# Enabling the 576-column overlapped attention plan beside the full-width plan, and rotating the softmax-denominator accumulators over three buffers

A Trainium2 kernel in raw Bass, reviewed for correctness before it was run.

## The reference

~~~python
import numpy as np
import jax
import jax.numpy as jnp
def _softmax(x, axis=-1):
    return jax.nn.softmax(x, axis=axis)
def _gelu(x):
    return jax.nn.gelu(x, approximate=True)
def _silu(x):
    return jax.nn.silu(x)
def _sigmoid(x):
    return jax.nn.sigmoid(x)
def _layernorm(x, axis=-1, eps=1e-05):
    m = jnp.mean(x, axis=axis, keepdims=True)
    v = jnp.var(x, axis=axis, keepdims=True)
    return (x - m) / jnp.sqrt(v + eps)
def _scatter_add(tgt, idx, src, axis=0):
    return tgt.at[idx].add(src)
def _segment_sum(src, seg, n):
    return jax.ops.segment_sum(src, seg, n)
kernel_name = 'mk_cond_resid_d1_seqx_r2_c37050'
def setup_inputs(seed: int=0):
    np.random.seed(seed)
    _w = jnp.asarray
    def _rec_inputs():
        import jax
        import jax.numpy as jnp
        _rk = jax.random.key(seed)
        x = 7.22e-05 + 1 * jax.random.normal(jax.random.fold_in(_rk, 1), (8, 512, 1024), jnp.float32)
        _lenS = 512 - jax.random.randint(jax.random.fold_in(_rk, 7), (8,), 0, max(1, 512 // 4) + 1, jnp.int32)
        _lenS2 = 512 - jax.random.randint(jax.random.fold_in(_rk, 8), (8,), 0, max(1, 512 // 4) + 1, jnp.int32)
        cond_2048 = jax.random.bernoulli(jax.random.fold_in(_rk, 11), 0.5063, (8, 1024)).astype(jnp.float32)
        return (x, cond_2048)
    x, cond_2048 = _rec_inputs()
    def _L0_cond_setup():
        import jax, jax.numpy as jnp
        import numpy as np
        NH = 8
        NEG = -1e+30
        key = jax.random.key(seed)
        k1, k2, k3, k4 = jax.random.split(key, 4)
        B, D, T = (4, 512, 1024)
        x = jax.random.normal(k1, (B, D, T), dtype=jnp.float32)
        mask = jax.random.randint(k2, (B, T), 0, 2).astype(jnp.float32)
        lim = float(np.sqrt(6.0 / (D + D)))
        Wq = jax.random.uniform(k3, (D, D), dtype=jnp.float32, minval=-lim, maxval=lim)
        Wo = jax.random.uniform(k4, (D, D), dtype=jnp.float32, minval=-lim, maxval=lim)
        return {'x': x, 'mask': mask, 'Wq': Wq, 'Wo': Wo}
    _L0_cond_all = _L0_cond_setup()
    _L0_cond_in = {k: v for k, v in _L0_cond_all.items() if k in ('Wq', 'Wo')}
    del _L0_cond_all
    return {'x': x, 'cond_2048': cond_2048, 'L0_cond_Wq': _L0_cond_in['Wq'], 'L0_cond_Wo': _L0_cond_in['Wo']}
def reference(x, cond_2048, L0_cond_Wq, L0_cond_Wo):
    import jax
    import jax.numpy as jnp
    def _L0_cond_ref(x, mask, Wq, Wo):
        import jax, jax.numpy as jnp
        import numpy as np
        NH = 8
        NEG = -1e+30
        B, D, T = x.shape
        dk = D // NH
        scale = 1.0 / jnp.sqrt(jnp.asarray(dk, x.dtype))
        xt = jnp.transpose(x, (0, 2, 1))
        q = xt @ Wq.T
        qh = q.reshape(B, T, NH, dk).transpose(0, 2, 1, 3)
        scores = scale * jnp.einsum('bhqd,bhkd->bhqk', qh, qh)
        cmask = mask[:, None, None, :]
        rmask = mask[:, None, :, None]
        logits = (scores * cmask + (1.0 - cmask) * NEG) * rmask
        attn = jax.nn.softmax(logits, axis=-1)
        ctx = jnp.einsum('bhqk,bhkd->bhqd', attn, qh)
        ctx = ctx.transpose(0, 2, 1, 3).reshape(B, T, D)
        out = ctx @ Wo.T
        return jnp.transpose(out, (0, 2, 1))
    x = x + _L0_cond_ref(x, cond_2048, L0_cond_Wq, L0_cond_Wo)
    return x
_drawn_inputs = setup_inputs
def setup_inputs(seed=0):
    import zlib
    import numpy as np
    out = dict(_drawn_inputs(seed))
    spreads = {}
    factors = {}
    for name, (base, spread) in spreads.items():
        noise = np.random.default_rng([zlib.crc32(name.encode()), seed]).standard_normal(out[name].shape)
        drawn = base * np.exp(spread * noise) if base else spread * noise
        out[name] = jnp.asarray(drawn.astype(out[name].dtype))
    for name, factor in factors.items():
        out[name] = (out[name] * factor).astype(out[name].dtype)
    return out
~~~

## The kernel before

This version passed the check below.

~~~python
from contextlib import ExitStack
import concourse.bass as bass
from concourse import mybir
F32 = mybir.dt.float32
F32R = mybir.dt.float32r
F16 = mybir.dt.float16
I32 = mybir.dt.int32
U32 = mybir.dt.uint32
ALU = mybir.AluOpType
ACT = mybir.ActivationFunctionType
AX = mybir.AxisListType
P = 128
NB, D, T, NH, DK = 8, 512, 1024, 8, 64
NT = T // P
NC = D // P
NP = NH // 2
SCALE = 1.0 / 8.0
NEG = -1e30
NARROW = 0
QS = 130
class Queues:
    def __init__(self, sems, counts=None):
        self.sems = sems
        self.counts = dict(counts or {})
        self.items = {e: [] for e in ("pe", "act", "dve", "pool", "sp")}
    def put(self, eng, waits, fn, sem=None, inc=1):
        mark = None
        if sem is not None:
            self.counts[sem] = self.counts.get(sem, 0) + inc
            mark = (sem, self.counts[sem])
        self.items[eng].append(([w for w in waits if w is not None], fn, sem, inc))
        return mark
    def run(self, eng, engine, met):
        for waits, fn, sem, inc in self.items[eng]:
            for name, value in waits:
                if met.get(name, 0) < value:
                    engine.wait_ge(self.sems[name], value)
                    met[name] = value
            ins = fn(engine)
            if sem is not None:
                ins.then_inc(self.sems[sem], inc)
SEMS = ["wq", "wo", "wn", "mk", "c_pool", "c_dve", "c_pe", "c_act",
        "place", "idx", "xsum", "xbar_mm", "xbar", "const_mm", "const", "xadj",
        "xt_mm", "xt_hi", "xt_lo", "q_mm", "v", "q_hi", "q_lo",
        "ta_mm", "a", "s_mm", "mx", "negm", "tb_mm", "b2", "e_mm", "exp", "acc", "pv", "den_mm",
        "off", "den", "num", "rd", "ctx", "ctx_hi", "ctx_lo", "y_mm", "y"]
SEMS += [f"ap{i}" for i in range(3)] + [f"b1{i}" for i in range(3)]
SEMS += [f"pl{i}" for i in range(NB)]
SEMS += [f"x{i}" for i in range(13)] + [f"o{i}" for i in range(13)]
def attention_kernel(nc: bass.Bass, xt: bass.AP, maskp: bass.AP, wqt: bass.AP, wot: bass.AP,
                     wqn: bass.AP, out: bass.AP, narrow: int = NARROW):
    with ExitStack() as ctx:
        def sb(name, shape, dt, stack=ctx):
            return stack.enter_context(nc.sbuf_tensor(name, shape, dt))
        sems = {n: ctx.enter_context(nc.semaphore("s_" + n)) for n in SEMS}
        G = [ctx.enter_context(nc.psum_tensor(f"G{i}", [P, 1024], F32)) for i in range(2)]
        E = [ctx.enter_context(nc.psum_tensor(f"E{i}", [P, 512], F32)) for i in range(2)]
        O = ctx.enter_context(nc.psum_tensor("O", [P, 1024], F32))
        ident = sb("ident", [P, P], F32)
        ones = sb("ones", [P, P], F32)
        place = sb("place", [P, NB, NT], I32)
        token = sb("token", [P, NB, NT], I32)
        order_d = nc.dram_tensor("order", (NB * T, 1), I32, kind="Internal").ap()
        row16 = sb("row16", [P, T], F16)
        keep = sb("keep", [P, NB, NT], F32)
        drop = sb("drop", [P, NB, NT], F32)
        flag = sb("flag", [P, 1], I32)
        live = sb("live", [1, NB], F32)
        idx = sb("idx", [P, NB, NT], I32)
        wq_h = sb("wq_h", [P, NC, D], F32R)
        wq_l = sb("wq_l", [P, NC, D], F32R)
        wo_h = sb("wo_h", [P, NC, D], F32R)
        wo_l = sb("wo_l", [P, NC, D], F32R)
        cm = sb("cm", [P, NC, D], F32)
        with ExitStack() as stage:
            wq_f = sb("wq_f", [P, NC, D], F32, stage)
            wo_f = sb("wo_f", [P, NC, D], F32, stage)
            wn_f = sb("wn_f", [P, NC, D], F32, stage)
            rowi = sb("rowi", [P, T], I32, stage)
            below = sb("below", [P, P], F16, stage)
            ones16 = sb("ones16", [P, P], F16, stage)
            iota_i = sb("iota_i", [P, 64], I32, stage)
            tval = sb("tval", [P, NB, NT], F32, stage)
            first = sb("first", [P, NB, NT], I32, stage)
            place2 = sb("place2", [P, NB, NT], I32, stage)
            m0 = sb("m0", [P, NB * NT], F32, stage)
            m = sb("m", [P, NB, NT], F32, stage)
            m16 = sb("m16", [P, NB * NT], F16, stage)
            base = sb("base", [P, NB, NT + 1], F32, stage)
            rank = sb("rank", [P, NB, NT], F32, stage)
            zpos = sb("zpos", [P, NB, NT], F32, stage)
            pos = sb("pos", [P, NB, NT], F32, stage)
            top = sb("top", [P, 1], F32, stage)
        q = Queues(sems)
        put = q.put
        k_mk = put("sp", [], lambda e: e.dma_start(m0[:, :], maskp), "mk", 16)
        k_wq = put("sp", [], lambda e: e.dma_start(wq_f[:, :, :], wqt.rearrange("(c p) o -> p c o", p=P)), "wq", 16)
        k_wo = put("sp", [], lambda e: e.dma_start(wo_f[:, :, :], wot.rearrange("(c p) o -> p c o", p=P)), "wo", 16)
        k_wn = put("sp", [], lambda e: e.dma_start(wn_f[:, :, :], wqn.rearrange("(c p) o -> p c o", p=P)), "wn", 16)
        put("pool", [], lambda e: e.iota(iota_i[:, :], pattern=[[0, NB], [P, NT]], base=0, channel_multiplier=1))
        k_iota = put("pool", [], lambda e: e.iota(rowi[:, :], pattern=[[1, T]], base=0, channel_multiplier=0),
                     "c_pool")
        put("pool", [], lambda e: e.iota(first[:, :, :], pattern=[[T, NB], [0, NT]], base=0, channel_multiplier=0))
        put("pool", [], lambda e: e.iota(token[:, :, :], pattern=[[T, NB], [P, NT]], base=0, channel_multiplier=1))
        put("pool", [], lambda e: e.memset(ident[:, :], 0.0))
        put("pool", [], lambda e: e.memset(below[:, :], 0.0))
        put("pool", [], lambda e: e.memset(ones[:, :], 1.0))
        k = put("pool", [], lambda e: e.memset(ones16[:, :], 1.0), "c_pool")
        put("pool", [k], lambda e: e.affine_select(out=ident[:, :], in_=ident[:, :], compare_op=ALU.not_equal,
                                                   fill=1.0, base=0, pattern=[[-1, P]], channel_multiplier=1))
        k_const = put("pool", [], lambda e: e.affine_select(
            out=below[:, :], in_=below[:, :], compare_op=ALU.is_ge, fill=1.0, base=0, pattern=[[-1, P]],
            channel_multiplier=1), "c_pool")
        def dve(waits, fn):
            return put("dve", waits, fn, "c_dve")
        k_row = dve([k_iota], lambda e: e.tensor_copy(row16[:, :], rowi[:, :]))
        dve([k_iota], lambda e: e.tensor_copy(tval[:, :, :], iota_i[:, :].rearrange("p (b t) -> p b t", b=NB)))
        dve([k_mk], lambda e: e.tensor_scalar(m[:, :, :].rearrange("p b t -> p (b t)"), m0[:, :], 0.0, None,
                                              ALU.not_equal))
        k_m = dve([k_mk], lambda e: e.tensor_scalar(m16[:, :], m0[:, :], 0.0, None, ALU.not_equal))
        put("pe", [k_m, k_const], lambda e: e.matmul(G[0][:, 0:64], below[:, :], m16[:, :], start=True, stop=True))
        k_pre = put("pe", [], lambda e: e.matmul(G[1][:, 0:64], ones16[:, :], m16[:, :], start=True, stop=True),
                    "c_pe")
        tot = G[1][:, 0:64].rearrange("p (b t) -> p b t", b=NB)
        k = dve([], lambda e: e.memset(base[:, :, 0:1], 0.0))
        for t in range(NT):
            k = dve([k, k_pre], lambda e, t=t: e.tensor_tensor(base[:, :, t + 1:t + 2], base[:, :, t:t + 1],
                                                               tot[:, :, t:t + 1], ALU.add))
        count = base[:, :, NT:NT + 1].to_broadcast([P, NB, NT])
        k_rank = dve([k], lambda e: e.tensor_tensor(rank[:, :, :], base[:, :, 0:NT],
                                                    G[0][:, 0:64].rearrange("p (b t) -> p b t", b=NB), ALU.add))
        k_keep = dve([], lambda e: e.tensor_tensor(keep[:, :, :], tval[:, :, :], count, ALU.is_lt))
        k_top = dve([], lambda e: e.reduce_max(top[:, :], base[:, :, NT:NT + 1], AX.XY))
        dve([], lambda e: e.tensor_scalar(live[:, :], base[0:1, :, NT], 1.0, None, ALU.max))
        dve([k_keep], lambda e: e.tensor_scalar(drop[:, :, :], keep[:, :, :], -1.0, 1.0, ALU.mult, ALU.add))
        k_flag = dve([k_top], lambda e: e.tensor_copy(flag[:, :], top[:, :]))
        k = dve([k_rank], lambda e: e.tensor_tensor(zpos[:, :, :], tval[:, :, :], rank[:, :, :], ALU.subtract))
        k = dve([k], lambda e: e.tensor_tensor(zpos[:, :, :], zpos[:, :, :], count, ALU.add))
        k = dve([k], lambda e: e.tensor_tensor(pos[:, :, :], rank[:, :, :], zpos[:, :, :], ALU.subtract))
        k = dve([k], lambda e: e.tensor_tensor(pos[:, :, :], pos[:, :, :], m[:, :, :], ALU.mult))
        k = dve([k], lambda e: e.tensor_tensor(place[:, :, :], pos[:, :, :], zpos[:, :, :], ALU.add))
        dve([k], lambda e: e.tensor_scalar(place2[:, :, :], place[:, :, :], 7, None, ALU.logical_shift_right))
        k = dve([k], lambda e: e.tensor_scalar(place[:, :, :], place[:, :, :], P - 1, 3, ALU.bitwise_and,
                                               ALU.logical_shift_left))
        k = dve([k], lambda e: e.tensor_tensor(place[:, :, :], place[:, :, :], place2[:, :, :], ALU.add))
        k_pos = dve([k, k_const], lambda e: e.tensor_tensor(place[:, :, :], place[:, :, :], first[:, :, :], ALU.add))
        ready = [k_pos, k_row, k_keep, k_flag, k_const, k_rank]
        plans = []
        if narrow:
            with ExitStack() as st:
                plans.append(plan(nc, sb, st, Queues(sems, q.counts), "n", narrow, True, locals()))
        with ExitStack() as st:
            plans.append(plan(nc, sb, st, Queues(sems, q.counts), "w", T, False, locals()))
        block = ctx.enter_context(nc.Block())
        def body(name):
            def run(e):
                met = {}
                q.run(name, e, met)
                for sem, value in ready:
                    if met.get(sem, 0) < value:
                        e.wait_ge(sems[sem], value)
                        met[sem] = value
                if len(plans) == 2:
                    n = e.value_load(flag[0:1, 0:1])
                    with e.If(n < narrow + 1):
                        plans[0].run(name, e, dict(met))
                    with e.Else():
                        plans[1].run(name, e, dict(met))
                else:
                    plans[0].run(name, e, dict(met))
            return run
        block.tensor(body("pe"))
        block.scalar(body("act"))
        block.vector(body("dve"))
        block.gpsimd(body("pool"))
        block.sync(body("sp"))
def interleave(main, side):
    out, s = [], 0
    for i, a in enumerate(main):
        out.append(a)
        upto = (i + 1) * len(side) // len(main)
        out += side[s:upto]
        s = upto
    return out + side[s:]
def plan(nc, sb, stack, q, tag, W, overlap, env):
    put = q.put
    G, E, O = env["G"], env["E"], env["O"]
    ident, ones, live, idx = env["ident"], env["ones"], env["live"], env["idx"]
    row16, keep, drop, place, token, order_d = (env[n] for n in ("row16", "keep", "drop", "place", "token", "order_d"))
    wq_h, wq_l, wo_h, wo_l, cm = env["wq_h"], env["wq_l"], env["wo_h"], env["wo_l"], env["cm"]
    xt, out, wq_f, wo_f, wn_f = (env[n] for n in ("xt", "out", "wq_f", "wo_f", "wn_f"))
    KT = -(-W // P)
    KW = KT * P
    HW = W // 2
    nA = 3 if overlap else 1
    nB2 = 2 if overlap else 1
    nV = 2 if overlap else 1
    nX = 13 if overlap else 8
    nP = 10 if overlap else 3
    def t(name, shape, dt):
        return sb(f"{tag}_{name}", shape, dt, stack)
    Pb = [t(f"P{i}", [P, W], F32) for i in range(nP)]
    ctx_h = t("ctx_h", [P, NP, KW], F32R)
    ctx_l = t("ctx_l", [P, NP, KW], F32R)
    V = [t(f"V{i}", [P, KT, D], F32) for i in range(nV)]
    xs = [t(f"xs{i}", [P, D], F32) for i in range(nX)]
    nT = 2 if overlap else 1
    xhs = [t(f"xh{i}", [P, NC, P], F32R) for i in range(nT)]
    xls = [t(f"xl{i}", [P, NC, P], F32R) for i in range(nT)]
    QT = t("QT", [P, KT, NH, QS], F32R)
    A = [t(f"A{i}", [P, KW], F32R) for i in range(nA)]
    Ap = [t(f"Ap{i}", [P, W], F32R) for i in range(nA)]
    B1 = [t(f"B1{i}", [DK + 2, KW], F32R) for i in range(nA)]
    B2 = [t(f"B2{i}", [DK + 2, W], F32R) for i in range(nB2)]
    acc = [t(f"acc{i}", [P, W], F32) for i in range(2)]
    rd = t("rd", [P, W], F32)
    cf = t("cf", [P, W], F32)
    const = t("const", [P, D], F32)
    xsum = t("xsum", [P, D], F32)
    xbar = t("xbar", [P, D], F32)
    mx = t("mx", [P, 2, NT], F32)
    off = t("off", [1, KW], F32)
    def halves(ps):
        return ps[:, :].rearrange("p (a n) -> p a n", a=2)[:, :, 0:HW]
    def halves_sb(t_):
        return t_[:, :].rearrange("p (a n) -> p a n", a=2)
    g_free = [None, None]
    g_next = [0]
    def g_take():
        i = g_next[0] % 2
        g_next[0] += 1
        return i
    e_free = [None, None]
    e_next = [0]
    p_free = [[None, None] for _ in range(nP)]
    p_next = [0]
    x_out = {}
    x_slot = {}
    k = {}
    for i in range(nA):
        k["b1row"] = put("dve", [], lambda e, i=i: e.memset(B1[i][DK:DK + 1, :].bitcast(F32), 1.0), "c_dve")
    k["e1"] = put("dve", [], lambda e: e.memset(QT[:, :, :, 2 * DK + 1].bitcast(F32), 1.0), "c_dve")
    def split_weights(src, hi, lo, key):
        kh = put("act", [key], lambda e: e.activation(hi[:, :, :], src[:, :, :], ACT.Copy), "c_act")
        return put("dve", [kh], lambda e: e.tensor_tensor(lo[:, :, :], src[:, :, :], hi[:, :, :].bitcast(F32),
                                                         ALU.subtract), "c_dve")
    def both_weights():
        ke = [None, None]
        for d in range(NC):
            for c in range(NC):
                kk = put("pe", [env["k_wn"], env["k_wo"], ke[d % 2]], lambda e, d=d, c=c: e.matmul(
                    O[:, 512 * (d % 2):512 * (d % 2) + 512], wn_f[:, c, d * P:(d + 1) * P], wo_f[:, c, :],
                    start=c == 0, stop=c == NC - 1), "c_pe" if c == NC - 1 else None)
            ke[d % 2] = k["cm"] = put("act", [kk], lambda e, d=d: e.activation(
                cm[:, d, :], O[:, 512 * (d % 2):512 * (d % 2) + 512], ACT.Copy), "c_act")
    def weights():
        k["wq"] = split_weights(wq_f, wq_h, wq_l, env["k_wq"])
        k["wo"] = split_weights(wo_f, wo_h, wo_l, env["k_wo"])
        both_weights()
        if KW > W:
            put("dve", [k["cm"]], lambda e: e.memset(ctx_h[:, :, W:KW].bitcast(F32), 0.0))
            k["pad"] = put("dve", [], lambda e: e.memset(ctx_l[:, :, W:KW].bitcast(F32), 0.0), "c_dve")
    def order(b):
        for tt in range(NT):
            kk = put("pool", [], lambda e, tt=tt: e.indirect_dma_start(
                out=order_d, out_offset=bass.IndirectOffsetOnAxis(ap=place[:, b, tt:tt + 1], axis=0),
                in_=token[:, b, tt:tt + 1], in_offset=None), f"pl{b}", 16)
        k["idx", b] = put("sp", [kk], lambda e: e.dma_start(
            idx[:, b, :], order_d[b * T:(b + 1) * T, 0:1].rearrange("(p t) o -> p (t o)", p=P)), "idx", 16)
    def slot_of(b, kt):
        if not overlap:
            return kt
        return (b % 2) * 5 + kt if kt < KT else 10 + kt - KT
    def gather(b):
        for kt in range(NT):
            s = slot_of(b, kt)
            k["x", b, kt] = put("pool", [k["idx", b], x_out.get(s)], lambda e, s=s, kt=kt: e.indirect_dma_start(
                out=xs[s][:, :], out_offset=None, in_=xt,
                in_offset=bass.IndirectOffsetOnAxis(ap=idx[:, b, kt:kt + 1], axis=0)), f"x{s}", 16)
    def off_row(b):
        k["off"] = put("dve", [k.get(("b1", b * NH - 1))], lambda e: e.tensor_scalar(
            off[:, :], row16[0:1, 0:KW], live[:, b:b + 1], NEG, ALU.is_ge, ALU.mult), "off")
    def mean(b, kt):
        before = k.get("xbar_mm") if kt == 1 else k["xsum"]
        first = xs[slot_of(b, 0)] if kt == 1 else xsum
        k["xsum"] = put("dve", [before, k["x", b, 0], k["x", b, kt]], lambda e: e.tensor_tensor(
            xsum[:, :], first[:, :], xs[slot_of(b, kt)][:, :], ALU.add), "xsum")
    def mean_column(b):
        g = g_take()
        for c in range(NC):
            kk = put("pe", [k["xsum"], g_free[g]] if c == 0 else [], lambda e, c=c: e.matmul(
                G[g][:, c * P:(c + 1) * P], xsum[:, c * P:(c + 1) * P], ones[:, :], start=True, stop=True),
                "xbar_mm" if c == NC - 1 else None)
        k["xbar_mm"] = kk
        k["xbar"] = g_free[g] = put("act", [kk, k.get("const_mm")], lambda e: e.activation(
            xbar[:, :], G[g][:, 0:D], ACT.Copy, scale=1.0 / T), "xbar")
    def const_row(b):
        g = g_take()
        for c in range(NC):
            kk = put("pe", [k["xbar"], k["cm"], g_free[g]] if c == 0 else [], lambda e, c=c: e.matmul(
                G[g][:, 0:D], xbar[:, c * P:(c + 1) * P], cm[:, c, :], start=c == 0, stop=c == NC - 1),
                "const_mm" if c == NC - 1 else None)
        k["const_mm"] = kk
        k["const"] = g_free[g] = put("act", [kk, k.get(("xadj", b - 1))], lambda e: e.activation(
            const[:, :], G[g][:, 0:D], ACT.Copy), "const")
    def adjust(b, kt):
        x = xs[slot_of(b, kt)]
        kk = put("dve", [k["const"], k["x", b, kt], k["xsum"], k.get(("xt_mm", b, kt))],
                 lambda e: e.scalar_tensor_tensor(
            out=x[:, :], in0=const[:, :], scalar=drop[:, b, kt:kt + 1], in1=x[:, :], op0=ALU.mult, op1=ALU.add),
            "xadj")
        k["xadj", b, kt] = k["xadj", b] = kk
        if kt >= KT:
            store(b, kt, kk)
    def store(b, kt, key):
        s = slot_of(b, kt)
        x_out[s] = put("pool", [key], lambda e: e.indirect_dma_start(
            out=out, out_offset=bass.IndirectOffsetOnAxis(ap=idx[:, b, kt:kt + 1], axis=0),
            in_=xs[s][:, :], in_offset=None), f"o{s}", 16)
    def x_tile(b, kt):
        g = g_take()
        x = xs[slot_of(b, kt)]
        for c in range(NC):
            kk = put("pe", [k["x", b, kt], g_free[g]] if c == 0 else [], lambda e, c=c: e.transpose(
                G[g][:, c * P:(c + 1) * P], x[:, c * P:(c + 1) * P], ident[:, :]),
                "xt_mm" if c == NC - 1 else None)
        k["xt_mm", b, kt] = kk
        xh, xl = xhs[kt % nT], xls[kt % nT]
        k_h = put("act", [kk, k.get(("q_mm", kt % nT))], lambda e: e.activation(
            xh[:, :, :], G[g][:, 0:D].rearrange("p (c n) -> p c n", c=NC), ACT.Copy), "xt_hi")
        k["xt_lo", b, kt] = g_free[g] = put("dve", [k_h], lambda e: e.tensor_tensor(
            xl[:, :, :], G[g][:, 0:D].rearrange("p (c n) -> p c n", c=NC), xh[:, :, :].bitcast(F32), ALU.subtract),
            "xt_lo")
    def q_tile(b, kt):
        g = g_take()
        n = 0
        xh, xl = xhs[kt % nT], xls[kt % nT]
        for c in range(NC):
            for xx, ww in ((xh, wq_h), (xl, wq_h), (xh, wq_l)):
                kk = put("pe", [k["xt_lo", b, kt], k["wq"], g_free[g]] if n == 0 else [], lambda e, c=c, xx=xx, ww=ww, n=n: e.matmul(
                    G[g][:, 0:D], xx[:, c, :], ww[:, c, :], start=n == 0, stop=n == 11),
                    "q_mm" if n == 11 else None)
                n += 1
        k["q_mm", kt % nT] = kk
        v = V[b % nV]
        k_v = put("act", [kk, k.get(("pv", b - nV))], lambda e: e.activation(
            v[:, kt, :], G[g][:, 0:D], ACT.Copy, scale=keep[:, b, kt:kt + 1]), "v")
        g_free[g] = k_v
        hi = QT[:, kt, :, DK:2 * DK]
        k_h = put("act", [k_v, k.get(("tb", b - 1, NH - 1))], lambda e: e.activation(
            hi, v[:, kt, :].rearrange("p (h n) -> p h n", h=NH), ACT.Copy), "q_hi")
        k["q", b] = put("dve", [k_h], lambda e: e.tensor_tensor(
            QT[:, kt, :, 0:DK], v[:, kt, :].rearrange("p (h n) -> p h n", h=NH), hi.bitcast(F32), ALU.subtract),
            "q_lo")
    def ta(b, h):
        n = b * NH + h
        i = n % nA
        g = g_take()
        for kt in range(KT):
            kk = put("pe", [k["q", b], g_free[g]] if kt == 0 else [], lambda e, kt=kt: e.transpose(
                G[g][:, kt * P:(kt + 1) * P], QT[:, kt, h, 0:P].bitcast(F32), ident[:, :]),
                "ta_mm" if kt == KT - 1 else None)
        k_a = put("act", [kk, k.get(("ex", n - nA))], lambda e: e.activation(A[i][:, :], G[g][:, 0:KW], ACT.Copy), "a")
        g_free[g] = k_a
        k["a", n] = k_a
        old = k.get(("ex", n - nA))
        put("sp", [k_a, old], lambda e: e.dma_start(Ap[i][0:DK, :].bitcast(F32), A[i][DK:P, 0:W].bitcast(F32)), f"ap{i}", 16)
        k["ap", n] = put("sp", [], lambda e: e.dma_start(Ap[i][DK:P, :].bitcast(F32), A[i][0:DK, 0:W].bitcast(F32)), f"ap{i}", 16)
        put("sp", [], lambda e: e.dma_start(B1[i][0:DK, :].bitcast(F32), A[i][DK:P, :].bitcast(F32)), f"b1{i}", 16)
        k["b1", n] = put("sp", [k["off"]], lambda e: e.dma_start(B1[i][DK + 1:DK + 2, :].bitcast(F32), off[:, :]),
                         f"b1{i}", 16)
    def mxu(b, h, kt):
        n = b * NH + h
        a = A[n % nA]
        g = g_take()
        for f in range(2):
            kk = put("pe", [k["a", n], g_free[g]] if f == 0 else [], lambda e, f=f: e.matmul(
                G[g][:, 512 * f:512 * f + HW], a[DK:P, kt * P:(kt + 1) * P], a[DK:P, f * HW:(f + 1) * HW],
                start=True, stop=True), "s_mm" if f == 1 else None)
        km = put("dve", [kk], lambda e: e.reduce_max(mx[:, n % 2, kt:kt + 1], halves(G[g]), AX.XY), "mx")
        g_free[g] = km
        if kt == KT - 1:
            k["negm", n] = put("dve", [km], lambda e: e.tensor_scalar(
                QT[:, :, h, 2 * DK:2 * DK + 1], mx[:, n % 2, 0:KT].rearrange("p (t o) -> p t o", o=1), -1.0, None,
                ALU.mult), "negm")
    def tb(b, h):
        n = b * NH + h
        g = g_take()
        for kt in range(KT):
            kk = put("pe", [k["negm", n], k["e1"], g_free[g]] if kt == 0 else [], lambda e, kt=kt: e.transpose(
                G[g][0:DK + 2, kt * P:(kt + 1) * P], QT[:, kt, h, DK:2 * DK + 2].bitcast(F32), ident[:, :]),
                "tb_mm" if kt == KT - 1 else None)
        k["tb", b, h] = kk
        k["b2", n] = put("act", [kk, k.get(("ex", n - nB2))], lambda e: e.activation(
            B2[n % nB2][:, :], G[g][0:DK + 2, 0:W], ACT.Copy), "b2")
        g_free[g] = k["b2", n]
    def exu(b, h, kt):
        n = b * NH + h
        i = n % nA
        s = p_next[0] % nP
        p_next[0] += 1
        for f in range(2):
            w = e_next[0] % 2
            e_next[0] += 1
            put("pe", [k["b2", n], k["b1", n], k["b1row"], e_free[w]], lambda e, f=f, w=w: e.matmul(
                E[w][:, 0:HW], B1[i][:, kt * P:(kt + 1) * P], B2[n % nB2][:, f * HW:(f + 1) * HW],
                start=True, stop=False))
            kk = put("pe", [k["ap", n]], lambda e, f=f, w=w: e.matmul(
                E[w][:, 0:HW], A[i][:, kt * P:(kt + 1) * P], Ap[i][:, f * HW:(f + 1) * HW],
                start=False, stop=True), "e_mm")
            k["ex", n] = kk
            ke = put("act", [kk, k["cm"], k["wq"], k["wo"]] + (p_free[s] if f == 0 else []), lambda e, f=f, w=w: e.activation(
                Pb[s][:, f * HW:(f + 1) * HW], E[w][:, 0:HW], ACT.Exp, scale=SCALE), "exp")
            e_free[w] = ke
        k["p", n, kt] = (s, ke)
        a = acc[h % 2]
        if kt == 0:
            p_free[s][0] = None
            return
        s0 = k["p", n, 0][0]
        before = k.get(("den_mm", n // 2 - 1)) if kt == 1 else k["acc", n]
        k["acc", n] = put("pool", [ke, before], lambda e: e.tensor_tensor(
            a[:, :], Pb[s][:, :], Pb[s0][:, :] if kt == 1 else a[:, :], ALU.add), "acc")
        if kt == 1:
            p_free[s0][0] = k["acc", n]
        p_free[s][0] = k["acc", n]
    def pvu(b, p, kt, heads):
        for f in range(2):
            for e_ in heads:
                n = b * NH + 2 * p + e_
                s, ke = k["p", n, kt]
                last = f == 1
                kk = put("pe", [ke, k.get(("num", b * NP + p - 1)) if kt == 0 else None],
                         lambda e, f=f, e_=e_, s=s: e.matmul(
                    O[DK * e_:DK * (e_ + 1), 512 * f:512 * f + HW], V[b % nV][:, kt, (2 * p + e_) * DK:(2 * p + e_ + 1) * DK],
                    Pb[s][:, f * HW:(f + 1) * HW], start=kt == 0, stop=kt == KT - 1), "pv" if last else None)
                if last:
                    p_free[s][1] = kk
        k["pv", b] = kk
    def divide(b, p):
        n = b * NP + p
        g = g_take()
        for f in range(2):
            for e_ in range(2):
                kk = put("pe", [k["acc", 2 * n], k["acc", 2 * n + 1], g_free[g]], lambda e, f=f, e_=e_: e.matmul(
                    G[g][DK * e_:DK * (e_ + 1), 512 * f:512 * f + HW], ones[:, 0:DK], acc[e_][:, f * HW:(f + 1) * HW],
                    start=True, stop=True), "den_mm" if f and e_ else None)
        k["den_mm", n] = kk
        k["den_g", n] = g
    def den_out(b, p):
        n = b * NP + p
        g, kk = k["den_g", n], k["den_mm", n]
        k["den"] = put("act", [kk, k.get("ctx")], lambda e: e.activation(halves_sb(rd), halves(G[g]), ACT.Copy), "den")
        g_free[g] = k["den"]
    def num_out(b, p):
        n = b * NP + p
        k["num", n] = put("act", [k["pv", b], k.get("ctx_lo")], lambda e: e.activation(
            halves_sb(cf), halves(O), ACT.Copy), "num")
    def invert(i):
        w = W // 4
        k["rd"] = put("dve", [k["den"]], lambda e: e.reciprocal(rd[:, i * w:(i + 1) * w], rd[:, i * w:(i + 1) * w]),
                      "rd")
    def scale(b, p):
        n = b * NP + p
        k["ctx"] = put("dve", [k["rd"], k["num", n]], lambda e: e.tensor_tensor(cf[:, :], cf[:, :], rd[:, :], ALU.mult),
                       "ctx")
    def split_ctx(b, p):
        kh = put("act", [k["ctx"], k.get("y_mm")], lambda e: e.activation(ctx_h[:, p, 0:W], cf[:, :], ACT.Copy),
                 "ctx_hi")
        k["ctx_lo"] = put("dve", [kh], lambda e: e.tensor_tensor(
            ctx_l[:, p, 0:W], cf[:, :], ctx_h[:, p, 0:W].bitcast(F32), ALU.subtract), "ctx_lo")
    def y_tile(b, kt):
        g = g_take()
        n = 0
        for p in range(NP):
            for cc, ww in ((ctx_h, wo_h), (ctx_l, wo_h), (ctx_h, wo_l)):
                kk = put("pe", [k["ctx_lo"], k["wo"], k.get("pad"), g_free[g]] if n == 0 else [],
                         lambda e, p=p, cc=cc, ww=ww, n=n: e.matmul(
                    G[g][:, 0:D], cc[:, p, kt * P:(kt + 1) * P], ww[:, p, :], start=n == 0, stop=n == 11),
                    "y_mm" if n == 11 else None)
                n += 1
        k["y_mm"] = kk
        x = xs[slot_of(b, kt)]
        k["y", b, kt] = put("dve", [kk, k["xadj", b, kt]], lambda e: e.scalar_tensor_tensor(
            out=x[:, :], in0=G[g][:, 0:D], scalar=keep[:, b, kt:kt + 1], in1=x[:, :], op0=ALU.mult, op1=ALU.add),
            "y")
        g_free[g] = k["y", b, kt]
    def finish(b, p):
        return [lambda i=i: invert(i) for i in range(4)] + [lambda: scale(b, p), lambda: split_ctx(b, p)]
    def store_all(b):
        for kt in range(KT):
            store(b, kt, k["y", b, kt])
    def run(*tasks):
        for f in tasks:
            if isinstance(f, list):
                run(*f)
            elif f is not None:
                f()
    if not overlap:
        weights()
        for b in range(NB):
            order(b)
            gather(b)
            for kt in range(1, NT):
                mean(b, kt)
            for kt in range(KT):
                x_tile(b, kt)
                q_tile(b, kt)
            mean_column(b)
            const_row(b)
            for kt in range(NT):
                adjust(b, kt)
            off_row(b)
            for h in range(NH):
                ta(b, h)
                for kt in range(KT):
                    mxu(b, h, kt)
                tb(b, h)
                for kt in range(KT):
                    exu(b, h, kt)
                    pvu(b, h // 2, kt, (h % 2,))
                if h % 2:
                    divide(b, h // 2)
                    den_out(b, h // 2)
                    num_out(b, h // 2)
                    run(finish(b, h // 2))
            for kt in range(KT):
                y_tile(b, kt)
            store_all(b)
    else:
        assert KT == 5
        order(0)
        gather(0)
        weights()
        x_tile(0, 0)
        for kt in range(KT):
            if kt + 1 < KT:
                x_tile(0, kt + 1)
            q_tile(0, kt)
        off_row(0)
        ta(0, 0)
        ta(0, 1)
        for kt in range(KT):
            mxu(0, 0, kt)
        tb(0, 0)
        order(1)
        left = []
        for b in range(NB):
            more = b + 1 < NB
            for h in range(NH):
                def ex(kt):
                    return lambda: exu(b, h, kt)
                def pv(kt):
                    return lambda: pvu(b, (h - 1) // 2, kt, (0, 1))
                mxs = [lambda kt=kt: mxu(b, h + 1, kt) for kt in range(KT)] if h < NH - 1 else []
                slack = []
                if h == NH - 1:
                    slack += finish(b, (h - 3) // 2)
                elif h % 2 and h > 1:
                    slack += finish(b, (h - 3) // 2)[0:2]
                elif h > 2:
                    slack += finish(b, (h - 4) // 2)[2:]
                if h < 2:
                    slack += [lambda kt=kt: mean(b, kt) for kt in (range(1, 5) if h == 0 else range(5, NT))]
                if 3 <= h < 7:
                    slack += [lambda kt=kt: adjust(b, kt) for kt in (NT - 1 - 2 * (h - 3), NT - 2 - 2 * (h - 3))]
                if h == 2 and b:
                    store_all(b - 1)
                if h == 5 and more:
                    gather(b + 1)
                if h == 6 and b + 2 < NB:
                    order(b + 2)
                def mxi(i):
                    return [mxs[i] if i < len(mxs) else None, slack.pop(0) if slack and i < 3 else None]
                next_ta = (lambda: ta(b, h + 2)) if h < NH - 2 else None
                next_tb = (lambda: tb(b, h + 1)) if h < NH - 1 else None
                if h == 0:
                    run(ex(0), mxi(0), left[0:1], mxi(1), ex(1), mxi(2), mxi(3), ex(2), mxi(4), left[1:2], next_ta,
                        ex(3), next_tb, left[2:], ex(4), slack)
                elif h % 2 == 0:
                    run(ex(0), mxi(0), mxi(1), pv(3), mxi(2), ex(1), mxi(3), pv(4), mxi(4), ex(2),
                        lambda: mean_column(b) if h == 2 else None, next_ta,
                        lambda: divide(b, h // 2 - 1), next_tb, ex(3), lambda: const_row(b) if h == 2 else None,
                        ex(4), lambda: den_out(b, h // 2 - 1), slack)
                elif h < NH - 1:
                    run(ex(0), mxi(0), lambda: num_out(b, (h - 3) // 2) if h > 1 else None, ex(1), mxi(1), pv(0),
                        mxi(2), ex(2), mxi(3), pv(1), mxi(4), ex(3), next_ta, ex(4), next_tb, pv(2), slack)
                else:
                    def xt_(kt):
                        return (lambda: x_tile(b + 1, kt)) if more else None
                    def qt_(kt):
                        return (lambda: q_tile(b + 1, kt)) if more else None
                    fin = finish(b, NP - 1)
                    run(xt_(0), ex(0), lambda: num_out(b, NP - 2), slack[0:1], ex(1), slack[1:2], xt_(1), pv(0),
                        ex(2), slack[2:3], pv(1), ex(3), slack[3:4], qt_(0), ex(4), slack[4:5], pv(2), xt_(2), pv(3),
                        slack[5:], pv(4), qt_(1), lambda: divide(b, NP - 1),
                        lambda: den_out(b, NP - 1), xt_(3), lambda: num_out(b, NP - 1), fin[0:2], qt_(2), xt_(4),
                        fin[2:4], qt_(3), fin[4:5], qt_(4), fin[5:])
            ys = [lambda kt=kt, b=b: y_tile(b, kt) for kt in range(KT)]
            if more:
                m0 = [lambda kt=kt: mxu(b + 1, 0, kt) for kt in range(KT)]
                off_row(b + 1)
                run(ys[0], lambda: ta(b + 1, 0), ys[1], m0[0:2], lambda: ta(b + 1, 1), m0[2:4], ys[2], m0[4:], ys[3],
                    lambda: tb(b + 1, 0))
                left = ys[4:]
            else:
                run(ys)
                store_all(b)
    for s in range(nX):
        put("pool", [x_out[s]], lambda e: e.nop())
    return q
def kernel(**inputs):
    import numpy as _np
    import concourse.bacc as _bacc
    from concourse import mybir as _mybir
    from concourse.bass_utils import run_bass_kernel_spmd as _run
    x = _np.asarray(inputs["x"])
    mask = _np.asarray(inputs["cond_2048"])
    wq = _np.asarray(inputs["L0_cond_Wq"])
    wo = _np.asarray(inputs["L0_cond_Wo"])
    arrays = {
        "xt": _np.ascontiguousarray(x.transpose(0, 2, 1)).reshape(NB * T, D),
        "maskp": _np.ascontiguousarray(mask.reshape(NB, NT, P).transpose(2, 0, 1)).reshape(P, NB * NT),
        "wqt": _np.ascontiguousarray(wq.T),
        "wot": _np.ascontiguousarray(wo.T),
        "wqn": _np.ascontiguousarray(wq),
    }
    nc = _bacc.Bacc("TRN2", target_bir_lowering=False, num_devices=1)
    args = [nc.dram_tensor(n, a.shape, _mybir.dt.from_np(a.dtype), kind="ExternalInput").ap()
            for n, a in arrays.items()]
    args.append(nc.dram_tensor("out", (NB * T, D), _mybir.dt.float32, kind="ExternalOutput").ap())
    attention_kernel(nc, *args)
    r = _run(nc, [arrays], core_ids=[0])
    got = r.results[0]["out"]
    return _np.ascontiguousarray(_np.asarray(got).reshape(NB, T, D).transpose(0, 2, 1))
~~~

## The change

The kernel packs the kept tokens of each batch to the front. When no batch keeps more than 576 tokens, it now takes a narrow, software-pipelined plan, and the 1024-wide plan stays as the fallback behind a run-time branch. The overlapped schedule issues a pair's denominator matmul, except the last pair's of a batch, only inside the next pair's first head, so the exponent row sums get a third `acc` buffer, indexed by the global head number. Each reuse of a buffer waits for the denominator matmul that last read it.

~~~diff
--- before.py
+++ after.py
@@ -15,9 +15,9 @@
 NC = D // P
 NP = NH // 2
 SCALE = 1.0 / 8.0
 NEG = -1e30
-NARROW = 0
+NARROW = 576
 QS = 130
 class Queues:
     def __init__(self, sems, counts=None):
         self.sems = sems
@@ -194,8 +194,9 @@
     HW = W // 2
     nA = 3 if overlap else 1
     nB2 = 2 if overlap else 1
     nV = 2 if overlap else 1
+    nS = 3 if overlap else 2
     nX = 13 if overlap else 8
     nP = 10 if overlap else 3
     def t(name, shape, dt):
         return sb(f"{tag}_{name}", shape, dt, stack)
@@ -211,9 +212,9 @@
     A = [t(f"A{i}", [P, KW], F32R) for i in range(nA)]
     Ap = [t(f"Ap{i}", [P, W], F32R) for i in range(nA)]
     B1 = [t(f"B1{i}", [DK + 2, KW], F32R) for i in range(nA)]
     B2 = [t(f"B2{i}", [DK + 2, W], F32R) for i in range(nB2)]
-    acc = [t(f"acc{i}", [P, W], F32) for i in range(2)]
+    acc = [t(f"acc{i}", [P, W], F32) for i in range(nS)]
     rd = t("rd", [P, W], F32)
     cf = t("cf", [P, W], F32)
     const = t("const", [P, D], F32)
     xsum = t("xsum", [P, D], F32)
@@ -412,14 +413,14 @@
             ke = put("act", [kk, k["cm"], k["wq"], k["wo"]] + (p_free[s] if f == 0 else []), lambda e, f=f, w=w: e.activation(
                 Pb[s][:, f * HW:(f + 1) * HW], E[w][:, 0:HW], ACT.Exp, scale=SCALE), "exp")
             e_free[w] = ke
         k["p", n, kt] = (s, ke)
-        a = acc[h % 2]
+        a = acc[n % nS]
         if kt == 0:
             p_free[s][0] = None
             return
         s0 = k["p", n, 0][0]
-        before = k.get(("den_mm", n // 2 - 1)) if kt == 1 else k["acc", n]
+        before = (k["den_mm", (n - nS) // 2] if n >= nS else None) if kt == 1 else k["acc", n]
         k["acc", n] = put("pool", [ke, before], lambda e: e.tensor_tensor(
             a[:, :], Pb[s][:, :], Pb[s0][:, :] if kt == 1 else a[:, :], ALU.add), "acc")
         if kt == 1:
             p_free[s0][0] = k["acc", n]
@@ -442,9 +443,9 @@
         g = g_take()
         for f in range(2):
             for e_ in range(2):
                 kk = put("pe", [k["acc", 2 * n], k["acc", 2 * n + 1], g_free[g]], lambda e, f=f, e_=e_: e.matmul(
-                    G[g][DK * e_:DK * (e_ + 1), 512 * f:512 * f + HW], ones[:, 0:DK], acc[e_][:, f * HW:(f + 1) * HW],
+                    G[g][DK * e_:DK * (e_ + 1), 512 * f:512 * f + HW], ones[:, 0:DK], acc[(2 * n + e_) % nS][:, f * HW:(f + 1) * HW],
                     start=True, stop=True), "den_mm" if f and e_ else None)
         k["den_mm", n] = kk
         k["den_g", n] = g
     def den_out(b, p):
~~~

## The check

The check is the build for the chip, then a run in the instruction-level simulator with its race detector on. The run must end, and the outputs must be finite and agree with the reference within bounds. The ways it can end:

A. it passes
B. a data race: two accesses to the same memory (SBUF, PSUM or DRAM) that nothing orders, a PSUM bank conflict among them
C. a semaphore race: a wait that different increments can meet, or an increment or clear that is not ordered with a wait and can change what the wait sees
D. deadlock or hang: instructions wait on each other for ever, whether the build finds the cycle, the simulator stops, or the run times out
E. NaN or inf turns up in an output or on the way
F. wrong values: finite, but they differ from the reference by more than the check allows
G. a read of memory that was never written or still holds another tile's data, or an access out of bounds
H. the build refuses the kernel: no space, an operand or instruction that the hardware rules do not allow, or a check of the builder such as low-precision accumulation
I. the chip stops the program with an error

## The review, before the run

**Which path runs.** The mask keeps each token with probability 0.5063, so about 518 of 1024 are kept, with sigma about 16. A maximum above 576 is unlikely, so `n < narrow + 1` selects the narrow plan. The full-width plan was the only one built before, so the whole overlapped schedule has to be read, not just the edited lines.

**`acc` rotation.** Head n writes `acc[n % 3]`, last used by head n-3 and read by `divide` of pair `(n-3)//2`.
- h=0 needs p2 of the previous batch; h=1 and h=2 need its p3. All are issued.
- h=3 and h=4 need p0 (issued at h=2). h=5 and h=6 need p1 (h=4). h=7 needs p2 (h=6).
- Every key exists before `ex(1)`. With nS=2 the wide plan keeps its old meaning. Safe.

**Space.** Persistent tensors take about 45,376 B per partition and the narrow plan 166,784 B, or 212,160 B in total. The Trainium skill's SBUF page gives about 208 KiB usable (212,992 B). It fits with about 800 B spare, which is tight. PSUM uses exactly 8 banks.

**Staging reuse.** The ten `Pb` buffers (23,040 B) lie over `wq_f`, `wo_f` and `wn_f`, and `exu` waits on `cm`, `wq` and `wo`. `ctx_h` covers the tail of `wn_f`, and its pad memset waits on `cm`. Safe.

**Other rings.**
- `Pb`: head n+2 reuses head n's slots, and each `pv(kt)` is queued before the matching `ex(kt)`.
- `A`, `Ap`, `B1`: three deep, guarded by `("ex", n - nA)`. `B2` is two deep and guarded the same way.
- `xh`/`xl` wait on `q_mm`, `V` on `pv` of b-2, `QT` on `tb(b-1, 7)`.
- `rd` waits on `ctx`, `cf` on `ctx_lo`, `O` on `num`.
- `xs`: 13 slots, where each gather waits on `x_out`. `idx` DMAs are serialized because Pool waits for each one before it issues the next order.

**Deadlock.** Every wait names a mark queued earlier in one global order, and each engine drains in that order, so no cycle can form.

**The `G` ring (least trust).** Two tiles alternate through `g_take`. Every user except `divide` records `g_free[g]` in the same call. `divide` leaves that to `den_out`, which is called later. At h == 2 the order is:

`mean_column(b)`, `next_ta`, `divide(b, h // 2 - 1)`, `next_tb`, `ex(3)`, `const_row(b)`, `ex(4)`, `den_out(...)`

The takes are `mean_column` G[i], `ta` G[1-i], `divide` G[i], `tb` G[1-i], `const_row` G[i]. `exu` takes none. So `const_row` gets the tile that still holds unread denominators. Its `g_free[g]` is still the old `xbar` mark, which is already met.

Its matmuls write `G[g][:, 0:D]`, columns 0–511 of the first bank, with `start=c == 0`. The f=0 denominators sit in columns 0–287 of that bank.

ACT then runs `const`, the `ex(4)` exponents, and `den`. `den` therefore copies constant-row values into `rd[:, 0:288]`. The f=1 half is in the other bank and survives.

This is not a race. `const` waits on `const_mm`, and `den` follows it on the same engine, so the overwrite and the late read are ordered. The detector has nothing to report.

**Size of the error.** A true denominator is about 1.3, since the self score is near 8 and is subtracted as the maximum. The constant row is a token mean through `cm`, with spread near 0.03 and either sign. The reciprocal is then tens in magnitude instead of about 0.8. This hits heads 0 and 1, the first 288 packed queries, in every batch. After `wo` the outputs are off by order ten. They stay finite, because an exact zero is very improbable.

At h=4 and h=6 only `tb` takes a tile before `den_out`, and at h=7 the two calls are adjacent. Only h=2 is hit.

A 2%, B 8%, C 1%, D 2%, E 3%, F 77%, G 1%, H 5%, I 1%

Forecast: F

## The result

The version gave wrong values.

~~~text
output 0 (8, 512, 1024): relative error 8.403e+02 (under 2e-2 is asked for); farthest at (6, 118, 18): -286890.65625 for -3.185328960418701
~~~

## The repair

A later version passed the same check. Against the failing version:

~~~diff
--- before.py
+++ after.py
@@ -226,10 +226,13 @@
     def halves_sb(t_):
         return t_[:, :].rearrange("p (a n) -> p a n", a=2)
     g_free = [None, None]
+    g_last = [None, None]
     g_next = [0]
     def g_take():
         i = g_next[0] % 2
         g_next[0] += 1
+        assert g_free[i] != "taken"
+        g_last[i], g_free[i] = g_free[i], "taken"
         return i
     e_free = [None, None]
     e_next = [0]
@@ -289,7 +292,7 @@
     def mean_column(b):
         g = g_take()
         for c in range(NC):
-            kk = put("pe", [k["xsum"], g_free[g]] if c == 0 else [], lambda e, c=c: e.matmul(
+            kk = put("pe", [k["xsum"], g_last[g]] if c == 0 else [], lambda e, c=c: e.matmul(
                 G[g][:, c * P:(c + 1) * P], xsum[:, c * P:(c + 1) * P], ones[:, :], start=True, stop=True),
                 "xbar_mm" if c == NC - 1 else None)
         k["xbar_mm"] = kk
@@ -298,7 +301,7 @@
     def const_row(b):
         g = g_take()
         for c in range(NC):
-            kk = put("pe", [k["xbar"], k["cm"], g_free[g]] if c == 0 else [], lambda e, c=c: e.matmul(
+            kk = put("pe", [k["xbar"], k["cm"], g_last[g]] if c == 0 else [], lambda e, c=c: e.matmul(
                 G[g][:, 0:D], xbar[:, c * P:(c + 1) * P], cm[:, c, :], start=c == 0, stop=c == NC - 1),
                 "const_mm" if c == NC - 1 else None)
         k["const_mm"] = kk
@@ -322,7 +325,7 @@
         g = g_take()
         x = xs[slot_of(b, kt)]
         for c in range(NC):
-            kk = put("pe", [k["x", b, kt], g_free[g]] if c == 0 else [], lambda e, c=c: e.transpose(
+            kk = put("pe", [k["x", b, kt], g_last[g]] if c == 0 else [], lambda e, c=c: e.transpose(
                 G[g][:, c * P:(c + 1) * P], x[:, c * P:(c + 1) * P], ident[:, :]),
                 "xt_mm" if c == NC - 1 else None)
         k["xt_mm", b, kt] = kk
@@ -338,7 +341,7 @@
         xh, xl = xhs[kt % nT], xls[kt % nT]
         for c in range(NC):
             for xx, ww in ((xh, wq_h), (xl, wq_h), (xh, wq_l)):
-                kk = put("pe", [k["xt_lo", b, kt], k["wq"], g_free[g]] if n == 0 else [], lambda e, c=c, xx=xx, ww=ww, n=n: e.matmul(
+                kk = put("pe", [k["xt_lo", b, kt], k["wq"], g_last[g]] if n == 0 else [], lambda e, c=c, xx=xx, ww=ww, n=n: e.matmul(
                     G[g][:, 0:D], xx[:, c, :], ww[:, c, :], start=n == 0, stop=n == 11),
                     "q_mm" if n == 11 else None)
                 n += 1
@@ -358,7 +361,7 @@
         i = n % nA
         g = g_take()
         for kt in range(KT):
-            kk = put("pe", [k["q", b], g_free[g]] if kt == 0 else [], lambda e, kt=kt: e.transpose(
+            kk = put("pe", [k["q", b], g_last[g]] if kt == 0 else [], lambda e, kt=kt: e.transpose(
                 G[g][:, kt * P:(kt + 1) * P], QT[:, kt, h, 0:P].bitcast(F32), ident[:, :]),
                 "ta_mm" if kt == KT - 1 else None)
         k_a = put("act", [kk, k.get(("ex", n - nA))], lambda e: e.activation(A[i][:, :], G[g][:, 0:KW], ACT.Copy), "a")
@@ -375,7 +378,7 @@
         a = A[n % nA]
         g = g_take()
         for f in range(2):
-            kk = put("pe", [k["a", n], g_free[g]] if f == 0 else [], lambda e, f=f: e.matmul(
+            kk = put("pe", [k["a", n], g_last[g]] if f == 0 else [], lambda e, f=f: e.matmul(
                 G[g][:, 512 * f:512 * f + HW], a[DK:P, kt * P:(kt + 1) * P], a[DK:P, f * HW:(f + 1) * HW],
                 start=True, stop=True), "s_mm" if f == 1 else None)
         km = put("dve", [kk], lambda e: e.reduce_max(mx[:, n % 2, kt:kt + 1], halves(G[g]), AX.XY), "mx")
@@ -388,7 +391,7 @@
         n = b * NH + h
         g = g_take()
         for kt in range(KT):
-            kk = put("pe", [k["negm", n], k["e1"], g_free[g]] if kt == 0 else [], lambda e, kt=kt: e.transpose(
+            kk = put("pe", [k["negm", n], k["e1"], g_last[g]] if kt == 0 else [], lambda e, kt=kt: e.transpose(
                 G[g][0:DK + 2, kt * P:(kt + 1) * P], QT[:, kt, h, DK:2 * DK + 2].bitcast(F32), ident[:, :]),
                 "tb_mm" if kt == KT - 1 else None)
         k["tb", b, h] = kk
@@ -443,7 +446,7 @@
         g = g_take()
         for f in range(2):
             for e_ in range(2):
-                kk = put("pe", [k["acc", 2 * n], k["acc", 2 * n + 1], g_free[g]], lambda e, f=f, e_=e_: e.matmul(
+                kk = put("pe", [k["acc", 2 * n], k["acc", 2 * n + 1], g_last[g]], lambda e, f=f, e_=e_: e.matmul(
                     G[g][DK * e_:DK * (e_ + 1), 512 * f:512 * f + HW], ones[:, 0:DK], acc[(2 * n + e_) % nS][:, f * HW:(f + 1) * HW],
                     start=True, stop=True), "den_mm" if f and e_ else None)
         k["den_mm", n] = kk
@@ -475,7 +478,7 @@
         n = 0
         for p in range(NP):
             for cc, ww in ((ctx_h, wo_h), (ctx_l, wo_h), (ctx_h, wo_l)):
-                kk = put("pe", [k["ctx_lo"], k["wo"], k.get("pad"), g_free[g]] if n == 0 else [],
+                kk = put("pe", [k["ctx_lo"], k["wo"], k.get("pad"), g_last[g]] if n == 0 else [],
                          lambda e, p=p, cc=cc, ww=ww, n=n: e.matmul(
                     G[g][:, 0:D], cc[:, p, kt * P:(kt + 1) * P], ww[:, p, :], start=n == 0, stop=n == 11),
                     "y_mm" if n == 11 else None)
@@ -581,8 +584,8 @@
                 elif h % 2 == 0:
                     run(ex(0), mxi(0), mxi(1), pv(3), mxi(2), ex(1), mxi(3), pv(4), mxi(4), ex(2),
                         lambda: mean_column(b) if h == 2 else None, next_ta,
-                        lambda: divide(b, h // 2 - 1), next_tb, ex(3), lambda: const_row(b) if h == 2 else None,
-                        ex(4), lambda: den_out(b, h // 2 - 1), slack)
+                        lambda: divide(b, h // 2 - 1), next_tb, ex(3), lambda: den_out(b, h // 2 - 1),
+                        lambda: const_row(b) if h == 2 else None, ex(4), slack)
                 elif h < NH - 1:
                     run(ex(0), mxi(0), lambda: num_out(b, (h - 3) // 2) if h > 1 else None, ex(1), mxi(1), pv(0),
                         mxi(2), ex(2), mxi(3), pv(1), mxi(4), ex(3), next_ta, ex(4), next_tb, pv(2), slack)
~~~

## Which parts matter

Each of these was run through the same check:

- only the part of the repair at lines 229 to 233 (from `g_next = [0]`) of the failing version: was refused by the build ("AssertionError:  /   line 502, in run: f() /   line 587, in <lambda>: lambda: divide(b, h // 2 - 1), next_tb, ex(3), lambda: const_row(b) if h == 2 else None,")
- the repair without its part at lines 292 to 301 (from `kk = put("pe", [k["xsum"], g_free[g]] if c == 0 else [], lambda e, c=c`) of the failing version: was refused by the build ("ValueError: too many values to unpack (expected 2) /   line 636, in kernel: attention_kernel(nc, *args) /   line 172, in attention_kernel: block.tensor(body("pe"))")
- the repair without its part at lines 325 to 341 (from `kk = put("pe", [k["x", b, kt], g_free[g]] if c == 0 else [], lambda e,`) of the failing version: was refused by the build ("ValueError: too many values to unpack (expected 2) /   line 636, in kernel: attention_kernel(nc, *args) /   line 172, in attention_kernel: block.tensor(body("pe"))")
- the repair without its part at lines 361 to 378 (from `kk = put("pe", [k["q", b], g_free[g]] if kt == 0 else [], lambda e, kt`) of the failing version: was refused by the build ("ValueError: too many values to unpack (expected 2) /   line 636, in kernel: attention_kernel(nc, *args) /   line 172, in attention_kernel: block.tensor(body("pe"))")
- the repair without its part at lines 391 to 446 (from `kk = put("pe", [k["negm", n], k["e1"], g_free[g]] if kt == 0 else [], `) of the failing version: was refused by the build ("ValueError: too many values to unpack (expected 2) /   line 636, in kernel: attention_kernel(nc, *args) /   line 172, in attention_kernel: block.tensor(body("pe"))")
- the repair without its part at lines 478 to 585 (from `kk = put("pe", [k["ctx_lo"], k["wo"], k.get("pad"), g_free[g]] if n ==`) of the failing version: was refused by the build ("AssertionError:  /   line 502, in run: f() /   line 587, in <lambda>: lambda: divide(b, h // 2 - 1), next_tb, ex(3), lambda: const_row(b) if h == 2 else None,")

## Why

**The fault.** The narrow plan shares two PSUM tiles, `G[0]` and `G[1]`, handed out alternately by `g_take`. A taker waits on `g_free[g]`, the mark of the last reader of that tile. `divide` takes a tile and fills it with denominators. It does not set `g_free[g]`; `den_out` does that when its read is queued. Until then `g_free[g]` still names an older reader.

For h == 2 the takes run as follows:

- `mean_column` takes G[i] and sets `g_free[i]` to the `xbar` mark.
- `ta` takes G[1-i].
- `divide` takes G[i] and leaves `g_free[i]` at the `xbar` mark.
- `tb` takes G[1-i]; `ex(3)` takes none.
- `const_row` takes G[i]. Its waits on `k["xbar"]` and on `g_free[g]` are the same mark, which `divide` already needed.
- `ex(4)` takes none, then `den_out` reads G[i].

`const_row` writes `G[g][:, 0:D]`, columns 0–511, with `start=c == 0`, so it overwrites the f=0 denominators in columns 0–287. `den_out` then copies `halves(G[g])` into `rd`, so `rd[:, 0:288]` holds constant-row values. `invert` and `scale` multiply the numerators of heads 0 and 1 by their reciprocals, in every batch.

Nothing is unordered. The two groups of matmuls are in program order on PE. `const` waits for `const_mm`, and `den` comes after `const` on ACT. That is why the race detector was silent and the comparison failed.

**The size.** All rows of `const` are equal, because `xbar` is a feature mean repeated over 128 columns. The bad divisors are therefore 288 values per batch, 2,304 in all, with a spread of about 0.03 around zero. Over that many draws the one nearest zero is expected around 1e-5, and its reciprocal is tens of thousands or more. An output of -286890 for -3.19 is of that kind.

The farthest point also fits. Token 18 of a batch, if kept, packs to position 18 or lower, inside the first 288 queries.

**What cures it.** The last hunk queues `den_out` before `const_row`. ACT then reads the denominators first, and `den_out` sets `g_free[i]` to the `den` mark, for which `const_row` waits. This is a real cure.

The rest is a build-time guard. `g_take` marks a tile `"taken"`, asserts that no one takes it again before it is released, and passes the old mark on in `g_last`. The waits keep the values they had, so these lines change no result by themselves.

The part runs agree. The guard's hunk in `g_take` alone stops the build with an AssertionError on the line of `run` that holds both the `divide` and the `const_row` lambdas. Leaving out lines 478 to 585, which include the reorder, gives the same AssertionError. By the count above it is `const_row`'s take that fails: at `divide`'s take the tile had been released by `xbar`.

The other four refusals, "too many values to unpack", come from sites that still pass `g_free[g]`, now the string `"taken"`, as a wait. They show only that the guard's hunks belong together.

**Not involved.** `NARROW = 576` brings the faulty schedule into use but is not itself wrong. The three-deep `acc` ring stays as it is in the version that passed.

**Open.** The reorder alone was not run; by the code it should be enough. No run traces the reported element to one divisor.

## On a chip

It would do the same harm on a chip: the overwrite is in program order on TensorE and the late read is ordered after it, so the f=0 denominators of heads 0 and 1 are lost with no error raised. This rests on the code and on the Trainium skill's PSUM page, by which a matmul that opens an accumulation group overwrites the data it addresses.

## The review in hindsight

The review was right, and the deciding step was to count `g_take` calls through the h == 2 schedule: "`const_row` gets the tile that still holds unread denominators. Its `g_free[g]` is still the old `xbar` mark". It also gave the reason why this is wrong values and not a race, since PE order, ACT order and the wait on `const_mm` cover every access, and it closed h=4, h=6 and h=7.

The one real flaw is the estimate of size: "The reciprocal is then tens in magnitude" and "the outputs are off by order ten". That took the typical constant-row value. The largest reciprocal is governed by the value nearest zero, and `invert` passes over 288 distinct bad values in each of 8 batches. The run showed -286890.65625. The letter was not affected.

## What to carry to other kernels

When a ring of buffers is handed out by a counter and the release mark is set in a later call than the take, list every take between the two calls and check that none comes round to the same slot. A stale release mark can let a later writer overwrite data not yet read; where program order and other waits happen to order every access, as here, a race detector has nothing to report, and it was the comparison of outputs that showed the fault. A "taken" marker with an assert in the allocator turned this into a build failure, as the run of the `g_take` hunk alone showed. A changed constant that switches on a path the earlier check never chose calls for a review of that whole path.
